# A change to a kernel

A Trainium2 kernel in raw Bass. Each change is traced through the code before it is run; then its result is given, and at the end why.

## The inputs

From the reference program:

~~~python
kernel_name = 'mk_audio_tower_d1_tok_audfeat256_r4_2fc61b'
~~~

The reference program's inputs, by name, type and shape:

~~~text
x: float32 [64, 125, 64]
L0_tok_A_log: float32 [3, 64, 64]
L0_tok_D: float32 [3, 64]
L0_tok_W_dbc: float32 [3, 129, 64]
L0_tok_W_dt: float32 [3, 64, 1]
L0_tok_b_dt: float32 [3, 64]
L0_attn_wqv_w: float32 [1536, 64]
L0_attn_wqv_b: float32 [1536]
L0_attn_wk: float32 [8, 64]
L0_attn_fanin_w: float32 [64, 64]
L0_attn_fanin_b: float32 [64]
L0_ffn_router_w1: float32 [64, 32]
L0_ffn_router_b1: float32 [32]
L0_ffn_router_w2: float32 [32, 6]
L0_ffn_router_b2: float32 [6]
L0_ffn_expert_w1: float32 [6, 64, 64]
L0_ffn_expert_b1: float32 [6, 64]
L0_ffn_expert_w2: float32 [6, 64, 64]
L0_ffn_expert_b2: float32 [6, 64]
L0_ffn_expert_w3: float32 [6, 64, 64]
L0_ffn_expert_b3: float32 [6, 64]
~~~

## The kernel

This version passes the check below. Parts that the changes do not touch are left out, as marked.

~~~python
import concourse.bass as bass
from concourse import mybir
from contextlib import ExitStack
import numpy as np
BATCH, SEQ, D, NS, LAYERS = 64, 125, 64, 64, 3
HB = BATCH // 2
LEN = [SEQ // 4 * 4, SEQ // 4 * 2, SEQ // 4]
CB = [4, 8, 16]
W = CB[0] * LEN[0]
assert all(CB[l] * LEN[l] == W for l in range(LAYERS)) and SEQ // 2 // 2 == SEQ // 4
CH = [HB // CB[l] for l in range(LAYERS)]
BASE = [0, CH[0], CH[0] + CH[1]]
NCH = sum(CH)
PAIRS = D // 2
T = LEN[2]
HALF = HB * T
COLS = HALF // 2
NHP = 4
NE = 6
TT = 4 * T
EPS = 1e-5
def build(nc, d, out):
    F = mybir.dt.float32
    BF = mybir.dt.bfloat16
# ... lines 25 to 27 left out
    AX = mybir.AxisListType
    ctx = ExitStack()
    ssm = ExitStack()
    with ctx:
        def sb(name, shape, dt=F, stack=ctx):
            return stack.enter_context(nc.sbuf_tensor(name, shape, dt))
        def sem(name):
            return ctx.enter_context(nc.semaphore(name))
        h_tok = sb("h_tok", [128, HALF])
        mean_w = sb("mean_w", [128, 128])
        ident = sb("ident", [128, 128])
# ... lines 39 to 44 left out
        key_rows = sb("key_rows", [128, 1])
# ... lines 46 to 50 left out
        b_r2 = sb("b_r2", [TT, NE])
        lower = sb("lower", [TT, 2, NE, NE])
        w_e1 = sb("w_e1", [128, 2, NE // 2, 128])
        b_e1 = sb("b_e1", [128, NE // 2])
        w_e2 = sb("w_e2", [128, NE // 2, 128])
        b_e2 = sb("b_e2", [128, NE // 2])
        w_e3 = sb("w_e3", [128, NE // 2, 128])
        b_e3 = sb("b_e3", [TT, NE * D])
        def sb1(name, shape, dt=F):
            return sb(name, shape, dt, ssm)
        x_l = [sb1("x_l0", [128, CH[0], W]), sb1("x_l1", [128, 2 * CH[1], W // 2]), sb1("x_l2", [128, 2 * CH[2], W // 2])]
        w_ssm = sb1("w_ssm", [128, LAYERS, 3, 128])
        vecs = sb1("vecs", [128, LAYERS, 2])
        a_neg = sb1("a_neg", [128, LAYERS, D])
# ... lines 65 to 75 left out
        skip_w = sb1("skip_w", [128, LAYERS, 128])
        neg_id = sb1("neg_id", [128, 128], BF)
# ... lines 78 to 82 left out
        RA, RH, RG = 8, 8, 8
# ... lines 84 to 88 left out
        ps_dx = ssm.enter_context(nc.psum_tensor("ps_dx", [128, 2, 2, 512], F))
        ps_y = ssm.enter_context(nc.psum_tensor("ps_y", [128, 512], F))
        ps_proj = ssm.enter_context(nc.psum_tensor("ps_proj", [128, 512], F))
        ssm.close()
        w_v = sb("w_v", [128, 2, 4, 256])
        normed = sb("normed", [128, HB, 32])
        h_att = sb("h_att", [128, HALF])
        res = sb("res", [128, HALF])
        cent = sb("cent", [128, HALF])
        sq = sb("sq", [128, HALF])
        rstd = sb("rstd", [128, HALF])
        scores = sb("scores", [128, 2, BATCH, 32])
        scores_t = sb("scores_t", [128, 2, BATCH, 32])
        esum = sb("esum", [128, 2, BATCH])
        qk = ExitStack()
        q_all = sb("q_all", [128, NHP, BATCH * T], F, qk)
        k_all = sb("k_all", [128, NHP, BATCH * T], F, qk)
        RD = 4
        diff = sb("diff", [128, RD, HALF], F, qk)
        dist = sb("dist", [128, RD, HALF], F, qk)
        qk.close()
        vals = ExitStack()
        v_all = sb("v_all", [128, BATCH, 2, 2, D], F, vals)
# ... lines 112 to 117 stand in the diff
        h2 = sb("h2", [128, NE // 2, 2, HALF])
        logit = sb("logit", [TT, 16, NE])
        prob = sb("prob", [TT, 16, NE])
        stat = sb("stat", [TT, 4, 16])
        beats = sb("beats", [TT, 2, 16, NE * NE])
        rank = sb("rank", [TT, 16, NE])
        gate = sb("gate", [TT, 16, NE])
        eo = sb("eo", [TT, 3, NE * D])
        mix = sb("mix", [TT, 16, D])
        fin = sb("fin", [TT, 16, D])
# ... lines 128 to 133 stand in the diff
        delta_bcast = sem("delta_bcast")
        dx_bcast = sem("dx_bcast")
        exp_done = sem("exp_done")
        u_done = sem("u_done")
        scan_done = sem("scan_done")
        prod_done = sem("prod_done")
# ... lines 140 to 150 left out
        weights_loaded = sem("weights_loaded")
# ... lines 152 to 163 left out
        scores_exp = sem("scores_exp")
        pad_zero = sem("pad_zero")
        softmax = sem("softmax")
        v_proj = sem("v_proj")
        v_ready = sem("v_ready")
        o_done = sem("o_done")
# ... lines 170 to 173 left out
        r1_done = sem("r1_done")
        rh_ready = sem("rh_ready")
        r2_done = sem("r2_done")
        route = sem("route")
        route_exp = sem("route_exp")
        e12_done = sem("e12_done")
# ... lines 180 to 185 stand in the diff
        final = sem("final")
        LAG = 7
        PRE = 9
        NDMA = 12 * 16
        A_Z, A_AZ, A_EZ, A_ONEPE, A_LNZ, A_HI, A_MID0, A_LO0, A_MID1, A_LO1 = range(1, 11)
        PER_ACT = 10
        D_SP0, D_LOST, D_DELTA, D_DX = range(1, 5)
        PER_DVE = 4
        def wait(eng, s, v):
            if isinstance(v, int) and v <= 0:
                return
            eng.wait_ge(s, v)
        def flat(t3, l, c):
            return t3[:, c, :] if l == 0 else t3[:, :, :].rearrange("p (c two) n -> p c (two n)", two=2)[:, c, :]
        def schedule(eng, step):
            for l in range(LAYERS):
                last = CH[l] - 1
                step((l, 0, 0), None if l == 0 else (l - 1, CH[l - 1] - 1, 1), (l, 1, 1))
                if last - 1 > 2:
                    with eng.Fori(0, (last - 1) // 2) as pair:
                        c = pair * 2 + 1
                        step((l, c, 1), (l, c - 1, 0), (l, c + 1, 0))
                        step((l, c + 1, 0), (l, c, 1), (l, c + 2, 1))
                elif last > 1:
                    step((l, 1, 1), (l, 0, 0), (l, 2, 0))
                    step((l, 2, 0), (l, 1, 1), (l, 3, 1))
                step((l, last, 1), (l, last - 1, 0), (l + 1, 0, 0) if l + 1 < LAYERS else None)
        TILES = [(hg, t, s, 2 * hg + hp) for hg in range(2) for t in range(T) for s in range(2) for hp in range(2)]
        BY_POOL = [i % 8 in (2, 5, 7) for i in range(len(TILES))]
        BY_DVE = [i % 16 in (1, 6, 11) for i in range(len(TILES))]
        made = [sum(1 for o in BY_POOL[:i + 1] if o == BY_POOL[i]) for i in range(len(TILES))]
        sized = [sum(1 for o in BY_DVE[:i + 1] if o == BY_DVE[i]) for i in range(len(TILES))]
        def wait_diff(eng, i):
            eng.wait_ge(diff_pool if BY_POOL[i] else diff_dve, made[i])
        def wait_dist(eng, i):
            if i >= 0:
                eng.wait_ge(dist_dve if BY_DVE[i] else dist_act, sized[i])
        def batches(t3, s):
            return t3[:, :, :] if s is None else t3[:, 16 * s:16 * s + 16, 0:T]
        LATER = [(mean_w, "mean_w"), (w_q, "w_q"), (b_q, "b_q"), (w_k, "w_k"), (sel_k, "sel_k"),
# ... lines 226 to 231 stand in the diff
            wait_dist(eng, i - RD)
            q = q_all[:, hp, s * HALF:(s + 1) * HALF].rearrange("p (b t) -> p b t", t=T)
            k = k_all[:, hp, s * HALF:(s + 1) * HALF].rearrange("p (b t) -> p b t", t=T)[:, :, t:t + 1].broadcast_to([128, HB, T])
            return engine.tensor_tensor(out=diff[:, i % RD, :].rearrange("p (b t) -> p b t", t=T), in0=q, in1=k, op=ALU.subtract)
# ... lines 236 to 252 stand in the diff
                for i, (piece, n) in enumerate(((hi, A_HI), (mid, A_MID1), (lo, A_LO1))):
                    sp.wait_ge(act_pre, PER_ACT * k + n)
                    for j in range(4):
# ... lines 256 to 261 stand in the diff
            schedule(sp, step)
            sp.wait_ge(y_copy, NCH)
            sp.dma_start(w_v[:], d["w_v"]).then_inc(w_v_loaded, 16)
            sp.wait_ge(final, 1)
            sp.dma_start(out, fin[:]).then_inc(stored, 16)
            sp.wait_ge(stored, 16)
# ... lines 268 to 275 stand in the diff
                    act.wait_ge(act_pre, PER_ACT * k + n)
                if part == 0:
                    wait(act, dve_pre, PER_DVE * k)
                    act.wait_ge(proj_done, 3 * k + 1)
                    nc.scalar.activation(z[:, 0:W], ps_proj[:, 0:W], ACT.Identity, bias=vecs[:, l, 1:2], scale=vecs[:, l, 0:1]).then_inc(act_pre, 1)
                    done(A_Z)
                    nc.scalar.activation(az[:, 0:W], z[:, 0:W], ACT.Abs).then_inc(act_pre, 1)
                elif part == 1:
                    wait(act, u_done, PAIRS * (k - 1))
# ... lines 285 to 287 left out
                    nc.scalar.activation(ez[:, 0:W], az[:, 0:W], ACT.Exp, scale=-1.0).then_inc(act_pre, 1)
                elif part == 2:
# ... lines 290 to 292 left out
                elif part == 3:
                    wait(act, prod_done, PAIRS * (k - 1))
                    act.wait_ge(proj_done, 3 * k + 3)
                    nc.scalar.activation(cmat[:, slot, :], ps_proj[:, 0:W], ACT.Copy).then_inc(proj_evac, 1)
                elif part == 4:
                    wait(act, parts_loaded, NDMA * k)
                    act.wait_ge(dve_pre, PER_DVE * k + D_DX)
                    nc.scalar.activation(hi[:, :, 0:W], src[:, :, 0:W], ACT.Copy).then_inc(act_pre, 1)
                else:
                    which, third = (part - 5) // 2, (part - 5) % 2
                    act.wait_ge(split_done, 4 * k + part - 4)
                    nc.scalar.activation((lo if third else mid)[:, which, 0:W], ps_proj[:, 0:W], ACT.Copy).then_inc(act_pre, 1)
            def finish(l, c, slot):
                k = BASE[l] + c
                act.wait_ge(reduce_done, PAIRS * (k + 1))
                if l < 2:
                    if not (isinstance(k, int) and k == 0):
                        act.wait_ge(pooled, k)
                    nc.scalar.activation(y_sb[:, 0:W], ps_y[:, 0:W], ACT.Copy, scale=0.5).then_inc(y_copy, 1)
# ... lines 312 to 319 stand in the diff
                if isinstance(c, int) and c == 0:
                    act.wait_ge(decay_zero, l + 1)
                for q in range(PAIRS):
                    G = PAIRS * k + q
                    wait(act, scan_done, G - RA + 1)
                    for r in range(2):
# ... lines 326 to 330 left out
                        nc.scalar.activation(dst[:, :, 1:], s[:, :, 1:], ACT.Exp, scale=a_neg[:, l, e:e + 1]).then_inc(exp_done, 1)
# ... lines 332 to 335 left out
            act.wait_ge(const_done, 2)
            schedule(act, step)
            finish(LAYERS - 1, CH[-1] - 1, 1)
            act.wait_ge(weights_loaded, 16 * len(LATER))
            def norm(n):
                for c in range(2):
                    cols = slice(c * COLS, (c + 1) * COLS)
                    act.wait_ge(ln["cent"], 2 * n + c + 1)
                    nc.scalar.activation(sq[:, cols], cent[:, cols], ACT.Square).then_inc(ln["sq"], 1)
                for c in range(2):
                    cols = slice(c * COLS, (c + 1) * COLS)
                    act.wait_ge(ln["eps"], 2 * n + c + 1)
                    nc.scalar.activation(rstd[:, cols], rstd[:, cols], ACT.Sqrt).then_inc(ln["sd"], 1)
            norm(0)
            for i in range(16):
                hp, s, c = i // 4, i // 2 % 2, i % 2
                act.wait_ge(q_proj, i + 1)
                nc.scalar.activation(q_all[:, hp, s * HALF + c * COLS:s * HALF + (c + 1) * COLS], P[:, 4 + i % 4, 0:COLS], ACT.Identity,
                                     bias=b_q[:, hp:hp + 1]).then_inc(q_ready, 1)
            def exps(hg):
                act.wait_ge(dist_used, len(TILES) // 2 * (hg + 1))
                act.wait_ge(pad_zero, 2)
                for i in range(4):
                    s, c = i // 2, i % 2
                    nc.scalar.activation(scores[:, hg, 32 * s + 16 * c:32 * s + 16 * c + 16, 0:T],
                                         P[:, 4 * hg + i, 0:COLS].rearrange("p (b t) -> p b t", t=T), ACT.Exp, scale=-0.125).then_inc(scores_exp, 1)
            for i in range(len(TILES)):
                if not BY_DVE[i]:
                    wait_diff(act, i)
                    wait(act, dist_used, i - RD + 1)
                    nc.scalar.activation(dist[:, i % RD, :], diff[:, i % RD, :], ACT.Abs).then_inc(dist_act, 1)
                if i == len(TILES) // 2 + 8:
                    exps(0)
            exps(1)
            for c in range(2):
                act.wait_ge(o_done, c + 1)
                nc.scalar.activation(sig[:, c, :], P[:, 4 + c, :], ACT.Sigmoid, scale=1.702).then_inc(sig_done, 1)
            norm(1)
            for c in range(2):
                act.wait_ge(r1_done, c + 1)
                nc.scalar.activation(rh[:, c * COLS:(c + 1) * COLS], P[0:64, 4 + c, 0:COLS], ACT.Relu, bias=b_r1[:, 0:1]).then_inc(rh_ready, 1)
            act.wait_ge(route, 3)
# ... lines 378 to 394 stand in the diff
                    dve.wait_ge(act_pre, PER_ACT * k + A_LNZ)
                    nc.vector.scalar_tensor_tensor(out=sp0[:, 0:W], in0=z[:, 0:W], scalar=0.0, in1=lnz[:, 0:W], op0=ALU.max, op1=ALU.add).then_inc(dve_pre, 1)
                    nc.vector.scalar_tensor_tensor(out=lost[:, 0:W], in0=onepe[:, 0:W], scalar=1.0, in1=ez[:, 0:W], op0=ALU.subtract, op1=ALU.subtract).then_inc(dve_pre, 1)
                elif part == 1:
                    dve.wait_ge(dve_pre, PER_DVE * k + D_LOST)
                    nc.vector.tensor_tensor(out=src[:, 0, 0:W], in0=sp0[:, 0:W], in1=lost[:, 0:W], op=ALU.subtract).then_inc(dve_pre, 1)
                else:
                    dve.wait_ge(dve_pre, PER_DVE * k + D_DELTA)
                    nc.vector.tensor_tensor(out=src[:, 1, 0:W], in0=src[:, 0, 0:W], in1=flat(x_l[l], l, c), op=ALU.mult).then_inc(dve_pre, 1)
            AT = {PRE + 6: 0, PRE + 7: 1, PRE + 8: 2}
# ... lines 405 to 411 stand in the diff
                    dve.wait_ge(y_copy, k + 1)
                    pairs = y_sb[:, 0:W].rearrange("p (b t) -> p b t", t=LEN[l])[:, :, 0:2 * LEN[l + 1]].rearrange("p b (t two) -> p b t two", two=2)
                    dst = x_l[l + 1][:, c, :].rearrange("p (b t) -> p b t", t=LEN[l + 1])
                    nc.vector.tensor_tensor(out=dst, in0=pairs[:, :, :, 0], in1=pairs[:, :, :, 1], op=ALU.add).then_inc(pooled, 1)
            def inputs(l, k, slot, q):
                G = PAIRS * k + q
                dve.wait_ge(dx_bcast, G + 1)
                wait(dve, prod_done, G - RH + 1)
                dst = h[:, q % RH, :].rearrange("p (r n) -> p r n", r=2)
                nc.vector.tensor_tensor(out=dst, in0=ps_dx[:, q % 2, :, 0:W], in1=bmat[:, slot, :].unsqueeze(1).broadcast_to([128, 2, W]), op=ALU.mult)\
                  .then_inc(u_done, 1)
            def step(chunk, prev, nxt):
                l, c, slot = chunk
                k = BASE[l] + c
                if isinstance(c, int) and c == 0:
                    wait(dve, scan_done, PAIRS * k)
                    for a in range(RA):
                        dst = decay[:, a, :].rearrange("p (b t) -> p b t", t=LEN[l])[:, :, 0:1]
                        last = nc.vector.memset(dst, 0.0)
# ... lines 431 to 436 stand in the diff
                        inputs(l, k, slot, q + 1)
                    dve.wait_ge(u_done, G + 1)
                    dve.wait_ge(exp_done, 2 * G + 2)
                    nc.vector.tensor_tensor_scan(out=h[:, q % RH, :], data0=decay[:, q % RA, :], data1=h[:, q % RH, :],
                                                 initial=0.0, op0=ALU.mult, op1=ALU.add).then_inc(scan_done, 1)
# ... lines 442 to 445 left out
            dve.wait_ge(const_done, 2)
            schedule(dve, step)
            dve.wait_ge(weights_loaded, 16 * len(LATER))
            def norm(n, x, dst, after):
                for c in range(2):
                    cols = slice(c * COLS, (c + 1) * COLS)
                    dve.wait_ge(ln["mean"], 2 * n + c + 1)
                    nc.vector.tensor_tensor(out=cent[:, cols], in0=x[:, cols], in1=P[:, c, 0:COLS], op=ALU.subtract).then_inc(ln["cent"], 1)
                for c in range(2):
                    cols = slice(c * COLS, (c + 1) * COLS)
                    dve.wait_ge(ln["var"], 2 * n + c + 1)
                    nc.vector.tensor_scalar(out=rstd[:, cols], in0=P[:, 2 + c, 0:COLS], scalar1=EPS, scalar2=None, op0=ALU.add).then_inc(ln["eps"], 1)
                for c in range(2):
                    cols = slice(c * COLS, (c + 1) * COLS)
                    dve.wait_ge(ln["sd"], 2 * n + c + 1)
                    nc.vector.reciprocal(sq[:, cols], rstd[:, cols]).then_inc(ln["rstd"], 1)
                    dve.wait_ge(ln["rstd"], 2 * n + c + 1)
                    nc.vector.tensor_tensor(out=dst(c), in0=cent[:, cols].rearrange("p (b t) -> p b t", t=T),
                                            in1=sq[:, cols].rearrange("p (b t) -> p b t", t=T), op=ALU.mult).then_inc(ln["out"], 1)
            dve.wait_ge(y_copy, NCH)
# ... lines 466 to 471 stand in the diff
                                    in1=normed[:, :, 0:T], op=ALU.add).then_inc(h_ready, 1)
            for hp in range(NHP):
                for i in range(4):
                    dve.wait_ge(k_proj, i + 1)
                    nc.vector.tensor_scalar(out=k_all[:, hp, i * COLS:(i + 1) * COLS], in0=P[:, i, 0:COLS], scalar1=w_k[:, hp:hp + 1], scalar2=None,
# ... lines 477 to 496 stand in the diff
                    wait(dve, dist_used, i - RD + 1)
                    nc.vector.tensor_scalar(out=dist[:, i % RD, :].bitcast(U32), in0=diff[:, i % RD, :].bitcast(U32), scalar1=0x7FFFFFFF, scalar2=None,
                                            op0=ALU.bitwise_and).then_inc(dist_dve, 1)
            for i, tile in enumerate(TILES):
# ... lines 501 to 511 stand in the diff
            for c in range(2):
                dve.wait_ge(sig_done, c + 1)
                nc.vector.tensor_tensor(out=gated[:, 16 * c:16 * c + 16, :].rearrange("p b t -> p (b t)"), in0=P[:, 4 + c, :], in1=sig[:, c, :], op=ALU.mult).then_inc(gated_done, 1)
            dve.wait_ge(h_ready, 1)
            for c in range(2):
                cols = slice(c * COLS, (c + 1) * COLS)
                dve.wait_ge(fan_done, c + 1)
                nc.vector.scalar_tensor_tensor(out=h_att[:, cols], in0=P[:, 6 + c, 0:COLS], scalar=b_fan[:, 0:1], in1=res[:, cols], op0=ALU.add, op1=ALU.add).then_inc(att_done, 1)
            dve.wait_ge(att_done, 2)
            norm(1, h_att, lambda c: f_in[:, c * COLS:(c + 1) * COLS].rearrange("p (b t) -> p b t", t=T), 0)
            link = [0]
            def chained(ins):
                link[0] += 1
                ins.then_inc(route, 1)
                dve.wait_ge(route, link[0])
            def per_expert(v):
                return v.unsqueeze(2).broadcast_to([TT, 16, NE])
            dve.wait_ge(r2_done, 1)
            chained(nc.vector.tensor_tensor(out=logit[:], in0=P[0:TT, 7, 0:96].rearrange("p (k e) -> p k e", e=NE),
                                            in1=b_r2[:, :].unsqueeze(1).broadcast_to([TT, 16, NE]), op=ALU.add))
            chained(nc.vector.reduce_max(stat[:, 0, :], logit[:], AX.X))
            chained(nc.vector.tensor_tensor(out=logit[:], in0=logit[:], in1=per_expert(stat[:, 0, :]), op=ALU.subtract))
            dve.wait_ge(route_exp, 1)
            chained(nc.vector.reduce_sum(stat[:, 1, :], prob[:], AX.X))
            chained(nc.vector.reciprocal(stat[:, 2, :], stat[:, 1, :]))
            chained(nc.vector.tensor_tensor(out=prob[:], in0=prob[:], in1=per_expert(stat[:, 2, :]), op=ALU.mult))
            for n, op in ((0, ALU.is_ge), (1, ALU.is_gt)):
                for e in range(NE):
                    chained(nc.vector.tensor_tensor(out=beats[:, n, :, e * NE:(e + 1) * NE], in0=prob[:], in1=prob[:, :, e:e + 1].broadcast_to([TT, 16, NE]), op=op))
                chained(nc.vector.tensor_tensor(out=beats[:, n, :, :], in0=beats[:, n, :, :], in1=lower[:, n, :, :].rearrange("p a b -> p (a b)").unsqueeze(1).broadcast_to([TT, 16, NE * NE]), op=ALU.mult))
            chained(nc.vector.tensor_tensor(out=beats[:, 0, :, :], in0=beats[:, 0, :, :], in1=beats[:, 1, :, :], op=ALU.add))
            chained(nc.vector.reduce_sum(rank[:].rearrange("p k e -> p (k e)"), beats[:, 0, :, :].rearrange("p k (i j) -> p (k i) j", j=NE), AX.X))
            chained(nc.vector.tensor_scalar(out=rank[:], in0=rank[:], scalar1=2.0, scalar2=None, op0=ALU.is_lt))
            dve.wait_ge(route_exp, 2)
# ... lines 546 to 570 stand in the diff
            dve.wait_ge(mixed, 16)
            for c in range(2):
                for s in range(2):
                    def tiles(t3):
                        return t3[:, 8 * c:8 * c + 8, :].rearrange("p (k s) (j l) -> p s k j l", s=2, j=4)[:, s, :, :, :]
                    last = nc.vector.tensor_tensor(out=tiles(fin), in0=tiles(mix), in1=P[0:TT, c, :].rearrange("p (k j s l) -> p s k j l", k=4, j=4, s=2)[:, s, :, :, :], op=ALU.add)
            last.then_inc(final, 1)
        @block.gpsimd
        def _(pool):
            def step(chunk, prev, nxt):
# ... lines 581 to 583 left out
                for q in range(PAIRS):
                    G = PAIRS * k + q
                    pool.wait_ge(scan_done, G + 1)
                    wait(pool, reduce_done, G - RG + 1)
                    nc.gpsimd.tensor_tensor(out=g[:, q % RG, :].rearrange("p (r n) -> p r n", r=2), in0=h[:, q % RH, :].rearrange("p (r n) -> p r n", r=2),
                                            in1=cmat[:, slot, :].unsqueeze(1).broadcast_to([128, 2, W]), op=ALU.mult).then_inc(prod_done, 1)
            schedule(pool, step)
            pool.wait_ge(k_ready, 16)
            pool.wait_ge(q_ready, 16)
# ... lines 593 to 601 stand in the diff
                k = BASE[l] + c
                cols = HALVES[half]
                if part < 3:
                    if part == 0:
                        if l > 0:
                            pe.wait_ge(pooled, BASE[l - 1] + 2 * c + 2)
                        wait(pe, act_pre, PER_ACT * k)
                    elif part == 1:
# ... lines 610 to 612 left out
                    last = nc.tensor.matmul(ps_proj[:, cols], w_ssm[:, l, (2, 0, 1)[part], :], flat(x_l[l], l, c)[:, cols], start=True, stop=True)
                    if half:
                        last.then_inc(proj_done, 1)
                elif part in (3, 5):
                    which = (part - 3) // 2
                    pe.wait_ge(act_pre, PER_ACT * k + (A_LO0 if which else A_HI))
                    pe.wait_ge(proj_evac, 2 * k + 2)
                    nc.tensor.matmul(ps_proj[:, cols], ident[:], src[:, which, cols], start=(half == 0), stop=False, skip_group_check=True)
                    last = nc.tensor.matmul(ps_proj[:, cols], neg_id[:], hi[:, which, cols], start=False, stop=True, skip_group_check=True)
                    if half:
                        last.then_inc(split_done, 1)
                elif half:
                    which = (part - 4) // 2
                    pe.wait_ge(act_pre, PER_ACT * k + (A_MID1 if which else A_MID0))
                    for cols in HALVES:
# ... lines 628 to 636 stand in the diff
                    if q == 0:
                        wait(pe, y_copy, BASE[l] + c)
                    cols = HALVES[q]
                    nc.tensor.matmul(ps_y[:, cols], skip_w[:, l, :], flat(x_l[l], l, c)[:, cols], start=(q == 0), stop=False, skip_group_check=True)
                for r in range(2):
                    j = (2 * q + r) % 4
                    last = nc.tensor.matmul(ps_y[32 * j:32 * j + 32, 0:W], sel_red[:, q // 2, :], g[:, q % RG, r * W:(r + 1) * W],
                                            start=False, stop=(q // 2 == 15), tile_position=(0, 32 * j), skip_group_check=True)
                last.then_inc(reduce_done, 1)
            AT = {PRE: (0, 0), PRE + 1: (0, 1), PRE + 3: (1, 0), PRE + 4: (1, 1), PRE + 6: (2, 0), PRE + 7: (2, 1), PRE + 10: (3, 0), PRE + 11: (3, 1),
                  PRE + 13: (4, 1), PRE + 15: (5, 0), PRE + 16: (5, 1), PRE + 18: (6, 1)}
            def step(chunk, prev, nxt):
                l, c, slot = chunk
# ... lines 650 to 655 stand in the diff
                    for r in range(2):
                        last = nc.tensor.matmul(ps_dx[:, q % 2, r, 0:W], sel_bc[:, el, :], parts[:, slot, (2 * q + r) % 4, 1, :], start=True, stop=True)
                    last.then_inc(dx_bcast, 1)
                    for r in range(2):
                        wait(pe, exp_done, 2 * G + r - 1)
                        nc.tensor.matmul(ps_delta[:, r, 0:W], sel_bc[:, el, :], parts[:, slot, (2 * q + r) % 4, 0, :], start=True, stop=True).then_inc(delta_bcast, 1)
                    if q >= LAG:
                        reduce(l, c, slot, q - LAG)
                    elif prev:
# ... lines 665 to 668 left out
            for q in range(PAIRS - LAG, PAIRS):
                reduce(LAYERS - 1, CH[-1] - 1, 1, q)
            pe.wait_ge(weights_loaded, 16 * len(LATER))
            def norm(n, x, ready, count):
                for c in range(2):
                    pe.wait_ge(ready, count)
                    nc.tensor.matmul(P[:, c, 0:COLS], mean_w[:], x[:, c * COLS:(c + 1) * COLS], start=True, stop=True).then_inc(ln["mean"], 1)
                for c in range(2):
                    pe.wait_ge(ln["sq"], 2 * n + c + 1)
                    nc.tensor.matmul(P[:, 2 + c, 0:COLS], mean_w[:], sq[:, c * COLS:(c + 1) * COLS], start=True, stop=True).then_inc(ln["var"], 1)
            norm(0, h_tok, y_copy, NCH)
            pe.wait_ge(ln["out"], 2)
            for i in range(4):
                s, c = i // 2, i % 2
                nc.tensor.matmul(P[:, i, 0:COLS], sel_k[:, s, :], normed[:, 16 * c:16 * c + 16, 0:T], start=True, stop=True).then_inc(k_proj, 1)
            for i in range(16):
                hp, s, c = i // 4, i // 2 % 2, i % 2
                wait(pe, q_ready, i - 3)
                nc.tensor.matmul(P[:, 4 + i % 4, 0:COLS], w_q[:, s, hp, :], normed[:, 16 * c:16 * c + 16, 0:T], start=True, stop=True).then_inc(q_proj, 1)
            pe.wait_ge(k_ready, 16)
            for i, (hg, t, s, hp) in enumerate(TILES):
                if i == len(TILES) // 2:
# ... lines 691 to 693 left out
                for c in range(2):
                    last = nc.tensor.matmul(P[lo_row:lo_row + 64, 4 * hg + 2 * s + c, 0:COLS], sel_key[:, t, :], dist[:, i % RD, c * COLS:(c + 1) * COLS],
                                            start=(t == 0), stop=(t == T - 1), tile_position=(0, lo_row))
                last.then_inc(dist_used, 1)
            pe.wait_ge(w_v_loaded, 16)
            pe.wait_ge(pad_zero, 1)
            pe.wait_ge(scores_exp, 4)
            for i in range(32):
                wait(pe, v_ready, i - 3)
                for b in (2 * i, 2 * i + 1):
                    for h4 in range(4):
# ... lines 705 to 721 stand in the diff
            norm(1, h_att, att_done, 2)
            pe.wait_ge(ln["out"], 4)
            for c in range(2):
                nc.tensor.matmul(P[0:64, 4 + c, 0:COLS], w_r1[:], f_in[:, c * COLS:(c + 1) * COLS], start=True, stop=True).then_inc(r1_done, 1)
            pe.wait_ge(rh_ready, 2)
# ... lines 727 to 745 stand in the diff
    f = np.float32
    e = np.arange(D)
    def chan(a):
        a = np.asarray(a)
        return np.repeat(a.reshape(4, 1, 16, *a.shape[1:]), 2, axis=1).reshape(128, *a.shape[1:])
    half_of = np.repeat(np.tile(np.arange(2), 4), 16)
    o = {}
    x = np.asarray(i["x"]).reshape(2, HB, SEQ, 4, 16)[:, :, :LEN[0]]
    o["x"] = np.ascontiguousarray(x.transpose(3, 0, 4, 1, 2).reshape(128, HB * LEN[0]))
    w = np.zeros((128, LAYERS, 3, 128), f)
    for l in range(LAYERS):
        wd = np.asarray(i["L0_tok_W_dbc"][l])
        for s in range(2):
            rows = half_of == s
            for part, block in ((0, wd[1:65]), (1, wd[65:129])):
                w[rows, l, part, 64 * s:64 * s + 64] = chan(block.T)[rows]
            w[np.ix_(rows, [l], [2], rows)] = chan(wd[0])[rows][:, None, None, None]
    o["w_ssm"] = w
    v = np.zeros((128, LAYERS, 2), f)
    o["skip_w"] = np.zeros((128, LAYERS, 128), f)
    for l in range(LAYERS):
# ... lines 767 to 769 left out
    o["vecs"] = v
    al = np.asarray(i["L0_tok_A_log"]).transpose(2, 0, 1)
    o["a_log"] = np.concatenate([al, al], axis=0)
    wq = np.asarray(i["L0_attn_wqv_w"]).reshape(3, 4, 2, D, D)
    o["w_q"] = np.zeros((128, 2, NHP, 128), f)
    o["w_v"] = np.zeros((128, 2, 4, 2, 2, D), f)
    wv = np.asarray(i["L0_attn_wqv_w"]).reshape(3, 2, 4, D, D)[1:]
    o["w_e1"] = np.zeros((128, 2, NE // 2, 128), f)
    o["w_r1"] = np.zeros((128, 2, 32), f)
    o["w_fan"] = np.zeros((2, D, 128), f)
    for s in range(2):
        rows = half_of == s
        o["w_q"][rows, s] = chan(wq[0].transpose(3, 0, 1, 2).reshape(D, NHP, 128))[rows]
        o["w_v"][rows, s] = chan(wv.transpose(4, 2, 0, 1, 3))[rows]
        o["w_e1"][rows, s] = chan(np.asarray(i["L0_ffn_expert_w1"]).transpose(1, 0, 2).reshape(D, NE // 2, 128))[rows]
# ... lines 785 to 792 left out
    bv = np.asarray(i["L0_attn_wqv_b"]).reshape(3, 2, 4, 1, D)[1:].transpose(2, 3, 0, 1, 4)
    o["b_v"] = np.broadcast_to(bv, (4, 32, 2, 2, D)).reshape(128, 256)
    o["b_fan"] = chan(i["L0_attn_fanin_b"])[:, None]
    o["b_r1"] = np.tile(np.asarray(i["L0_ffn_router_b1"]), 2)[:, None]
    o["w_r2"] = np.zeros((2, 32, 2, NE), f)
# ... lines 798 to 800 left out
    o["b_r2"] = np.broadcast_to(np.asarray(i["L0_ffn_router_b2"]), (TT, NE))
    for n in (2, 3):
        w = np.zeros((2, D, NE // 2, 2, D), f)
# ... lines 804 to 808 left out
    o["b_e3"] = np.broadcast_to(np.asarray(i["L0_ffn_expert_b3"]).reshape(1, NE * D), (TT, NE * D))
    return o
def constants():
    f = np.float32
    o = {}
    s = np.zeros((2, 64, 16, 2, 16), f)
# ... lines 815 to 818 left out
    o["neg_id"] = -np.eye(128, dtype=f).astype(np.dtype("bfloat16"))
    b = np.zeros((3, 2, 16, 16, 2, 64), f)
# ... lines 821 to 825 left out
    chan_of = (np.arange(4)[:, None, None] * 16 + np.zeros((1, 2, 1), int) + np.arange(16)).reshape(128)
    o["mean_w"] = ((half_of[:, None] == half_of[None, :]) / D).astype(f)
    o["ident"] = np.eye(128, dtype=f)
    o["sel_k"] = np.stack([((half_of == s)[:, None] & (chan_of[:, None] == np.tile(np.arange(D), 2)[None, :])) for s in range(2)], axis=1).astype(f)
    k = np.zeros((2, D, T, 2, 32), f)
# ... lines 831 to 834 left out
    o["key_rows"] = (np.arange(128) % 32 < T).astype(f)[:, None]
    own, other = np.meshgrid(np.arange(NE), np.arange(NE), indexing="ij")
    o["lower"] = np.broadcast_to(np.stack([other < own, other > own]).astype(f), (TT, 2, NE, NE))
    return o
def kernel(**inputs):
# ... lines 840 to 845 left out
    out = nc.dram_tensor("out", (TT, 16, D), _mybir.dt.float32, kind="ExternalOutput").ap()
    build(nc, d, out)
    r = _run(nc, [{"in_" + k: a for k, a in arrays.items()}], core_ids=[0])
    o = r.results[0]["out"].reshape(4, T, 8, 2, D)
    return np.ascontiguousarray(o.transpose(3, 2, 0, 1, 4).reshape(BATCH, T, D))
~~~

## The check

Each version is built for the chip and then run in the instruction-level simulator with its race detector on. The run must end, and the outputs must be finite and agree with the reference within bounds. A version can fail by a data race, a semaphore race, a deadlock, NaN or inf, wrong values, a read of memory that it has not written, or a refusal by the build. The simulator fills memory that was never written with NaN and refuses most reads of bytes that still belong to an earlier tile. The race detector takes semaphore waits and drains, with what follows from them, as order. Queue order serves between TensorE's matmuls and transposes, except in the row-tile case below; on another engine it does not order a compute instruction's write after an earlier compute instruction's read, whatever the distance. It also counts as data races, when nothing orders them, two engines on one PSUM bank and 32-partition quadrant, reads included; two matmuls from different row tiles of one tiling mode into one bank and quadrant; and two Pool instructions in which different Q7 cores both read or both write the same 16 partitions, the cores being counted from each operand's start partition. A wait on an engine's compute instruction covers its earlier compute instructions. Most reads of SBUF or PSUM bytes last written under another tensor's name are refused, padding included.

## Change 1, to the kernel above

~~~diff
--- before.py
+++ after.py
@@ -112,6 +112,7 @@
         sig = sb("sig", [128, 2, 512], F, vals)
         gated = sb("gated", [128, HB, 32], F, vals)
         vals.close()
+        zeros = sb("zeros", [128, 512])
         f_in = sb("f_in", [128, HALF])
         rh = sb("rh", [64, HALF])
         h1 = sb("h1", [128, NE // 2, 2, HALF])
@@ -128,6 +129,9 @@
         P = ctx.enter_context(nc.psum_tensor("P", [128, 8, 512], F))
         x_first = sem("x_first")
         x_rest = sem("x_rest")
+        proj_loaded = sem("proj_loaded")
+        split_loaded = sem("split_loaded")
+        a_loaded = sem("a_loaded")
         w_loaded = sem("w_loaded")
         a_exp = sem("a_exp")
         const_done = sem("const_done")
@@ -180,6 +184,7 @@
         e12_relu = sem("e12_relu")
         e3_done = sem("e3_done")
         e3_used = sem("e3_used")
+        gates_ready = sem("gates_ready")
         mixing = sem("mixing")
         mixed = sem("mixed")
         back = sem("back")
@@ -226,6 +231,8 @@
                  (b_v, "b_v"), (sel_key, "sel_key"), (key_rows, "key_rows"), (w_fan, "w_fan"), (b_fan, "b_fan"), (w_r1, "w_r1"),
                  (b_r1, "b_r1"), (w_r2, "w_r2"), (b_r2, "b_r2"), (lower, "lower"), (w_e1, "w_e1"), (b_e1, "b_e1"), (w_e2, "w_e2"),
                  (b_e2, "b_e2"), (w_e3, "w_e3"), (b_e3, "b_e3")]
+        HIDDEN = [(s, c, layer, pair) for s in range(2) for c in range(2) for layer in range(2) for pair in range(NE // 2)]
+        LAST = [(s, k // 4, k, 2 * k + s) for s in range(2) for k in range(8)]
         block = ctx.enter_context(nc.Block())
         def difference(engine, eng, i, tile):
             hg, t, s, hp = tile
@@ -236,17 +243,14 @@
         @block.sync
         def _(sp):
             sp.dma_start(x_l[0][:, 0, :], d["x"][:, 0:W]).then_inc(x_first, 16)
-            sp.dma_start(w_ssm[:], d["w_ssm"]).then_inc(w_loaded, 16)
-            sp.dma_start(vecs[:], d["vecs"]).then_inc(w_loaded, 16)
+            sp.dma_start(w_ssm[:, 0, :, :], d["w_ssm"][:, 0, :, :]).then_inc(proj_loaded, 16)
+            sp.dma_start(vecs[:], d["vecs"]).then_inc(proj_loaded, 16)
+            sp.dma_start(neg_id[:], d["neg_id"]).then_inc(split_loaded, 16)
+            sp.dma_start(ident[:], d["ident"]).then_inc(split_loaded, 16)
+            sp.dma_start(a_neg[:], d["a_log"]).then_inc(a_loaded, 16)
             sp.dma_start(sel_bc[:], d["sel_bc"]).then_inc(w_loaded, 16)
-            sp.dma_start(a_neg[:], d["a_log"]).then_inc(w_loaded, 16)
             sp.dma_start(sel_red[:], d["sel_red"]).then_inc(w_loaded, 16)
             sp.dma_start(skip_w[:], d["skip_w"]).then_inc(w_loaded, 16)
-            sp.dma_start(neg_id[:], d["neg_id"]).then_inc(w_loaded, 16)
-            sp.dma_start(ident[:], d["ident"]).then_inc(w_loaded, 16)
-            sp.dma_start(x_l[0][:, 1:CH[0], :], d["x"][:, W:].rearrange("p (c n) -> p c n", n=W)).then_inc(x_rest, 16)
-            for tile, name in LATER:
-                sp.dma_start(tile[:], d[name]).then_inc(weights_loaded, 16)
             def load_parts(l, c, slot):
                 k = BASE[l] + c
                 wait(sp, dx_bcast, PAIRS * (k - 1))
@@ -256,6 +260,10 @@
                         sp.dma_start(parts[32 * i:32 * i + 32, slot, j, :, 0:W], piece[32 * j:32 * j + 32, :, 0:W])\
                           .then_inc(parts_loaded, 16)
             load_parts(0, 0, 0)
+            sp.dma_start(x_l[0][:, 1:CH[0], :], d["x"][:, W:].rearrange("p (c n) -> p c n", n=W)).then_inc(x_rest, 16)
+            sp.dma_start(w_ssm[:, 1:LAYERS, :, :], d["w_ssm"][:, 1:LAYERS, :, :]).then_inc(x_rest, 16)
+            for tile, name in LATER:
+                sp.dma_start(tile[:], d[name]).then_inc(weights_loaded, 16)
             def step(chunk, prev, nxt):
                 if nxt:
                     load_parts(*nxt)
@@ -268,8 +276,6 @@
         @block.scalar
         def _(act):
             act.preload_act_table_set("natural_log_exp_and_others")
-            act.wait_ge(const_done, 1)
-            nc.scalar.activation(a_neg[:], a_neg[:], ACT.Exp).then_inc(a_exp, 1)
             def prelude(l, c, slot, part):
                 k = BASE[l] + c
                 def done(n):
@@ -312,8 +318,12 @@
                 else:
                     nc.scalar.activation(h_tok[:, c * W:(c + 1) * W], ps_y[:, 0:W], ACT.Copy).then_inc(y_copy, 1)
             AT = {PRE + 1: 0, PRE + 4: 1, PRE + 5: 2, PRE + 7: 3, PRE + 9: 4, PRE + 12: 5, PRE + 14: 6, PRE + 17: 7, PRE + 19: 8}
+            act.wait_ge(proj_loaded, 32)
             for part in range(9):
                 prelude(0, 0, 0, part)
+                if part == 3:
+                    act.wait_ge(const_done, 1)
+                    nc.scalar.activation(a_neg[:], a_neg[:], ACT.Exp).then_inc(a_exp, 1)
             def step(chunk, prev, nxt):
                 l, c, slot = chunk
                 k = BASE[l] + c
@@ -378,17 +388,14 @@
             nc.scalar.activation(prob[:], logit[:], ACT.Exp).then_inc(route_exp, 1)
             act.wait_ge(route, 6)
             nc.scalar.activation(gate[:], prob[:], ACT.Exp).then_inc(route_exp, 1)
-            for i in range(24):
-                layer, pair, s, c = i // 12, i // 4 % 3, i // 2 % 2, i % 2
+            for i, (s, c, layer, pair) in enumerate(HIDDEN):
                 act.wait_ge(e12_done, i + 1)
                 nc.scalar.activation((h2 if layer else h1)[:, pair, s, c * COLS:(c + 1) * COLS], P[:, i % 4, 0:COLS], ACT.Relu,
                                      bias=(b_e2 if layer else b_e1)[:, pair:pair + 1]).then_inc(e12_relu, 1)
         @block.vector
         def _(dve):
-            dve.wait_ge(w_loaded, 128)
-            nc.vector.tensor_scalar(out=a_neg[:], in0=a_neg[:], scalar1=80.0, scalar2=None, op0=ALU.min).then_inc(const_done, 1)
-            dve.wait_ge(a_exp, 1)
-            nc.vector.tensor_scalar(out=a_neg[:], in0=a_neg[:], scalar1=-1.0, scalar2=None, op0=ALU.mult).then_inc(const_done, 1)
+            dve.wait_ge(a_loaded, 16)
+            nc.vector.tensor_scalar(out=a_neg[:], in0=a_neg[:], scalar1=88.0, scalar2=None, op0=ALU.min).then_inc(const_done, 1)
             def prelude(l, c, slot, part):
                 k = BASE[l] + c
                 if part == 0:
@@ -405,7 +412,8 @@
             dve.wait_ge(x_first, 16)
             for part in range(3):
                 prelude(0, 0, 0, part)
-            dve.wait_ge(x_rest, 16)
+            dve.wait_ge(a_exp, 1)
+            nc.vector.tensor_scalar(out=a_neg[:], in0=a_neg[:], scalar1=-1.0, scalar2=None, op0=ALU.mult).then_inc(const_done, 1)
             def finish(l, c, slot):
                 if l < 2:
                     k = BASE[l] + c
@@ -431,6 +439,8 @@
                     last.then_inc(decay_zero, 1)
                 dve.wait_ge(proj_evac, 2 * k + 1)
                 inputs(l, k, slot, 0)
+                if isinstance(k, int) and k == 0:
+                    dve.wait_ge(x_rest, 32)
                 for q in range(PAIRS):
                     G = PAIRS * k + q
                     if q + 1 < PAIRS:
@@ -466,6 +476,7 @@
             dve.wait_ge(reduce_done, PAIRS * NCH)
             nc.vector.memset(normed[:, :, T:32], 0.0).then_inc(pad_zero, 1)
             nc.vector.memset(scores[:, :, :, T:32], 0.0).then_inc(pad_zero, 1)
+            nc.vector.memset(zeros[:], 0.0).then_inc(pad_zero, 1)
             norm(0, h_tok, lambda c: normed[:, 16 * c:16 * c + 16, 0:T], 0)
             dve.wait_ge(ln["out"], 2)
             nc.vector.tensor_tensor(out=res[:, :].rearrange("p (b t) -> p b t", t=T), in0=h_tok[:, :].rearrange("p (b t) -> p b t", t=T),
@@ -477,20 +488,24 @@
                                             op0=ALU.mult).then_inc(k_ready, 1)
             dve.wait_ge(k_ready, 16)
             dve.wait_ge(q_ready, 16)
-            def soft(hg):
-                dve.wait_ge(scores_exp, 4 * (hg + 1))
+            def soft(hg, n):
                 sc = scores[:, hg, :, :]
-                nc.vector.reduce_sum(esum[:, hg, :], sc, AX.X).then_inc(softmax, 1)
-                dve.wait_ge(softmax, 6 * hg + 1)
-                nc.vector.tensor_scalar(out=esum[:, hg, :], in0=esum[:, hg, :], scalar1=1.0, scalar2=None, op0=ALU.add).then_inc(softmax, 1)
-                dve.wait_ge(softmax, 6 * hg + 2)
-                nc.vector.reciprocal(esum[:, hg, :], esum[:, hg, :]).then_inc(softmax, 1)
-                dve.wait_ge(softmax, 6 * hg + 3)
-                nc.vector.tensor_scalar(out=esum[:, hg, :], in0=esum[:, hg, :], scalar1=key_rows[:, 0:1], scalar2=None, op0=ALU.mult).then_inc(softmax, 1)
-                dve.wait_ge(softmax, 6 * hg + 4)
-                nc.vector.tensor_tensor(out=sc, in0=sc, in1=esum[:, hg, :].unsqueeze(2).broadcast_to([128, BATCH, 32]), op=ALU.mult).then_inc(softmax, 1)
-                dve.wait_ge(softmax, 6 * hg + 5)
-                nc.vector.transpose(scores_t[:, hg, :, :].rearrange("p b t -> p (b t)"), sc.rearrange("p b t -> p (b t)")).then_inc(softmax, 1)
+                if n == 0:
+                    dve.wait_ge(scores_exp, 4 * (hg + 1))
+                    ins = nc.vector.reduce_sum(esum[:, hg, :], sc, AX.X)
+                else:
+                    dve.wait_ge(softmax, 6 * hg + n)
+                if n == 1:
+                    ins = nc.vector.tensor_scalar(out=esum[:, hg, :], in0=esum[:, hg, :], scalar1=1.0, scalar2=None, op0=ALU.add)
+                elif n == 2:
+                    ins = nc.vector.reciprocal(esum[:, hg, :], esum[:, hg, :])
+                elif n == 3:
+                    ins = nc.vector.tensor_scalar(out=esum[:, hg, :], in0=esum[:, hg, :], scalar1=key_rows[:, 0:1], scalar2=None, op0=ALU.mult)
+                elif n == 4:
+                    ins = nc.vector.tensor_tensor(out=sc, in0=sc, in1=esum[:, hg, :].unsqueeze(2).broadcast_to([128, BATCH, 32]), op=ALU.mult)
+                elif n == 5:
+                    ins = nc.vector.transpose(scores_t[:, hg, :, :].rearrange("p b t -> p (b t)"), sc.rearrange("p b t -> p (b t)"))
+                ins.then_inc(softmax, 1)
             def size(i):
                 if i >= 0 and BY_DVE[i]:
                     wait_diff(dve, i)
@@ -501,11 +516,12 @@
                 if not BY_POOL[i]:
                     difference(nc.vector, dve, i, tile).then_inc(diff_dve, 1)
                 size(i - 1)
-                if i == len(TILES) // 2 + 24:
-                    soft(0)
+                if i in range(len(TILES) // 2 + 24, len(TILES) // 2 + 30):
+                    soft(0, i - len(TILES) // 2 - 24)
             size(len(TILES) - 1)
-            soft(1)
             for i in range(32):
+                if i % 4 == 2 and i // 4 < 6:
+                    soft(1, i // 4)
                 dve.wait_ge(v_proj, i + 1)
                 nc.vector.tensor_tensor(out=v_all[:, 2 * i:2 * i + 2, :, :, :].rearrange("p b f g w -> p b (f g w)"), in0=P[:, i % 4, :].rearrange("p (b n) -> p b n", b=2),
                                         in1=b_v[:, :].unsqueeze(1).broadcast_to([128, 2, 256]), op=ALU.add).then_inc(v_ready, 1)
@@ -546,25 +562,16 @@
             chained(nc.vector.tensor_tensor(out=gate[:], in0=gate[:], in1=rank[:], op=ALU.mult))
             chained(nc.vector.reduce_sum(stat[:, 3, :], gate[:], AX.X))
             chained(nc.vector.reciprocal(stat[:, 0, :], stat[:, 3, :]))
-            chained(nc.vector.tensor_tensor(out=gate[:], in0=gate[:], in1=per_expert(stat[:, 0, :]), op=ALU.mult))
-            def experts(v):
-                return v.rearrange("p (e o) -> p e o", e=NE)
-            def weigh(i):
-                dve.wait_ge(e3_used, i + 1)
-                nc.vector.tensor_tensor(out=experts(eo[:, i % 3, :]), in0=experts(eo[:, i % 3, :]), in1=gate[:, i, :].unsqueeze(2).broadcast_to([TT, NE, D]),
-                                        op=ALU.mult).then_inc(mixing, 1)
+            nc.vector.tensor_tensor(out=gate[:], in0=gate[:], in1=per_expert(stat[:, 0, :]), op=ALU.mult).then_inc(gates_ready, 1)
             def collect(i):
                 dve.wait_ge(mixing, i + 1)
-                nc.vector.reduce_sum(mix[:, i, :], eo[:, i % 3, :].rearrange("p (e o) -> p o e", e=NE), AX.X).then_inc(mixed, 1)
+                nc.vector.reduce_sum(mix[:, LAST[i][3], :], eo[:, i % 3, :].rearrange("p (e o) -> p o e", e=NE), AX.X).then_inc(mixed, 1)
             for i in range(16):
                 dve.wait_ge(e3_done, i + 1)
                 wait(dve, mixed, i - 2)
                 nc.vector.tensor_tensor(out=eo[:, i % 3, :], in0=P[0:TT, 4 + i % 3, 0:NE * D], in1=b_e3[:], op=ALU.add).then_inc(e3_used, 1)
-                if i:
-                    weigh(i - 1)
                 if i > 1:
                     collect(i - 2)
-            weigh(15)
             collect(14)
             collect(15)
             dve.wait_ge(back, 8)
@@ -593,9 +600,14 @@
             for i, tile in enumerate(TILES):
                 if BY_POOL[i]:
                     difference(nc.gpsimd, pool, i, tile).then_inc(diff_pool, 1)
+            pool.wait_ge(gates_ready, 1)
+            for i in range(16):
+                pool.wait_ge(e3_used, i + 1)
+                v = eo[:, i % 3, :].rearrange("p (e o) -> p e o", e=NE)
+                nc.gpsimd.tensor_tensor(out=v, in0=v, in1=gate[:, LAST[i][3], :].unsqueeze(2).broadcast_to([TT, NE, D]), op=ALU.mult).then_inc(mixing, 1)
         @block.tensor
         def _(pe):
-            pe.wait_ge(w_loaded, 128)
+            pe.wait_ge(proj_loaded, 32)
             pe.wait_ge(x_first, 16)
             HALVES = (slice(0, W // 2), slice(W // 2, W))
             def project(l, c, slot, part, half):
@@ -628,9 +640,11 @@
                         last = nc.tensor.matmul(ps_proj[:, cols], neg_id[:], mid[:, which, cols], start=False, stop=True, skip_group_check=True)
                     last.then_inc(split_done, 1)
             for part in range(7):
+                if part == 3:
+                    pe.wait_ge(split_loaded, 32)
                 for half in range(2):
                     project(0, 0, 0, part, half)
-            pe.wait_ge(x_rest, 16)
+            pe.wait_ge(w_loaded, 48)
             def reduce(l, c, slot, q):
                 pe.wait_ge(prod_done, PAIRS * (BASE[l] + c) + q + 1)
                 if q < 2:
@@ -650,6 +664,8 @@
                 k = BASE[l] + c
                 pe.wait_ge(parts_loaded, NDMA * (k + 1))
                 for q in range(PAIRS):
+                    if isinstance(k, int) and k == 0 and q == PRE:
+                        pe.wait_ge(x_rest, 32)
                     G = PAIRS * k + q
                     el = q // 2
                     wait(pe, u_done, G - 1)
@@ -705,17 +721,21 @@
                         last = nc.tensor.matmul(P[32 * h4:32 * h4 + 32, i % 4, 256 * (b % 2):256 * (b % 2) + 256], normed[:, b % HB, :], w_v[:, b // HB, h4, :],
                                                 start=True, stop=True, tile_position=(0, 32 * h4))
                 last.then_inc(v_proj, 1)
+            pe.wait_ge(pad_zero, 3)
             pe.wait_ge(softmax, 12)
             pe.wait_ge(scores_exp, 8)
             pe.wait_ge(v_ready, 32)
-            for b32 in range(HB):
-                for s in range(2):
-                    b = s * HB + b32
+            for c in range(2):
+                nc.tensor.matmul(P[:, 4 + c, :], ident[:], zeros[:], start=True, stop=False, skip_group_check=True)
+                for first in range(16 * c, 16 * c + 16, 8):
                     for n, (f, hg) in enumerate(((0, 0), (0, 1), (1, 0), (1, 1))):
-                        last = nc.tensor.matmul(P[64 * s:64 * s + 64, 4 + b32 // 16, 32 * (b32 % 16):32 * (b32 % 16) + 32], v_all[:, b, f, hg, :],
-                                                (scores if f else scores_t)[:, hg, b, :], start=(n == 0), stop=(n == 3), tile_position=(0, 64 * s))
-                if b32 % 16 == 15:
-                    last.then_inc(o_done, 1)
+                        for b32 in range(first, first + 8):
+                            for s in range(2):
+                                b = s * HB + b32
+                                last = nc.tensor.matmul(P[64 * s:64 * s + 64, 4 + c, 32 * (b32 % 16):32 * (b32 % 16) + 32], v_all[:, b, f, hg, :],
+                                                        (scores if f else scores_t)[:, hg, b, :], start=False, stop=(n == 3), tile_position=(0, 64 * s),
+                                                        skip_group_check=True)
+                last.then_inc(o_done, 1)
             for c in range(2):
                 pe.wait_ge(gated_done, c + 1)
                 nc.tensor.matmul(P[:, 6 + c, 0:COLS], w_fan[:], gated[:, 16 * c:16 * c + 16, 0:T], start=True, stop=True).then_inc(fan_done, 1)
@@ -727,19 +747,22 @@
             for k in range(8):
                 last = nc.tensor.matmul(P[0:TT, 7, 2 * NE * k:2 * NE * (k + 1)], rh[:, TT * k:TT * (k + 1)], w_r2[:], start=True, stop=True)
             last.then_inc(r2_done, 1)
-            for i in range(24):
-                layer, pair, s, c = i // 12, i // 4 % 3, i // 2 % 2, i % 2
-                cols = slice(c * COLS, (c + 1) * COLS)
-                wait(pe, e12_relu, max(i - 3, i - 11 if layer else 0))
-                nc.tensor.matmul(P[:, i % 4, 0:COLS], w_e2[:, pair, :] if layer else w_e1[:, s, pair, :], h1[:, pair, s, cols] if layer else f_in[:, cols],
-                                 start=True, stop=True).then_inc(e12_done, 1)
-            pe.wait_ge(e12_relu, 24)
-            for i in range(16):
-                k, s = i // 2, i % 2
+            def last_layer(i):
+                s, c, k, _ = LAST[i]
+                pe.wait_ge(e12_relu, 6 * (i // 4 + 1))
                 wait(pe, e3_used, i - 2)
                 for pair in range(NE // 2):
                     last = nc.tensor.matmul(P[0:TT, 4 + i % 3, 128 * pair:128 * pair + 128], h2[:, pair, s, TT * k:TT * (k + 1)], w_e3[:, pair, :], start=True, stop=True)
                 last.then_inc(e3_done, 1)
+            for i, (s, c, layer, pair) in enumerate(HIDDEN):
+                cols = slice(c * COLS, (c + 1) * COLS)
+                wait(pe, e12_relu, i - 2 if layer else i - 3)
+                nc.tensor.matmul(P[:, i % 4, 0:COLS], w_e2[:, pair, :] if layer else w_e1[:, s, pair, :], h1[:, pair, s, cols] if layer else f_in[:, cols],
+                                 start=True, stop=True).then_inc(e12_done, 1)
+                if i >= 6 and i % 6 >= 2:
+                    last_layer(4 * (i // 6 - 1) + i % 6 - 2)
+            for n in range(12, 16):
+                last_layer(n)
             for k in range(8):
                 nc.tensor.transpose(P[0:TT, k // 4, 128 * (k % 4):128 * (k % 4) + 128], h_att[:, TT * k:TT * (k + 1)], ident[:]).then_inc(back, 1)
 def lay_out(i):
~~~

### Trace

1. Hunks in order.
   - `zeros = sb("zeros", [128, 512])` after `vals.close()`: 2048 B per partition.
   - Semaphores `proj_loaded`, `split_loaded`, `a_loaded`, `gates_ready`.
   - Tables `HIDDEN` (24 entries) and `LAST` (16 entries).
   - SP: loads split over the new semaphores. The rest of `x`, layers 1 and 2 of `w_ssm`, and `LATER` move after `load_parts(0, 0, 0)`.
   - ACT: waits `proj_loaded`; the Exp of `a_neg` moves after part 3; the hidden relus follow `HIDDEN`.
   - DVE: `a_neg` clamp at 88, second multiply later, `x_rest` at 32, memset of `zeros`, `soft` in six stages, weighing removed, `collect` through `LAST`.
   - Pool: weighing of `eo`.
   - PE: new startup waits; attention output in banks 4 and 5 started by a zero matmul; experts interleaved in banks 0-3 and 4-6.

2. Startup, SP against PE. PE waits `proj_loaded` 32 (layer 0 of `w_ssm`, `vecs`) and `x_first` 16, which covers parts 0-2. Part 3 uses `ident` and `neg_id`, after `split_loaded` 32. Can SP block in `load_parts(0, 0, 0)` before something PE needs? It waits `act_pre` up to A_LO1, which needs parts 0-6 and the clamp and Exp of `a_neg`, and their inputs are issued earlier. No cycle.

3. PE then waits `w_loaded` 48 = `sel_bc`, `sel_red`, `skip_w`. Chunk 1 and the later `w_ssm` layers are first used at q = PRE = 9, behind `pe.wait_ge(x_rest, 32)`. `reduce(..., 0)` at q = 7 reads chunk 0 of `x_l0` only. DVE waits `x_rest` 32 before its q loop. Each of these shared semaphores is waited at its full total.

4. `a_neg`. DVE clamps after `a_loaded` 16 (`const_done` 1), ACT waits 1 and runs Exp (`a_exp` 1), DVE waits that and negates (`const_done` 2), and both engines wait 2 before `schedule`. DVE's preludes need ACT parts 0-2, which are issued before the Exp; ACT part 4 comes after the Exp and needs only DVE's preludes. exp(88) is about 1.7e38, finite in fp32. Closed.

5. `soft`. Stage n of group 0 runs at tiles half+24 to half+29, and `exps(0)` is issued on ACT at half+8, so no cycle arises. Group 1 runs at v-loop i = 2, 6, ..., 22. Stage 0 waits `scores_exp` 8, whose source banks 4-7 are not touched by the v loop's banks 0-3. Stage n waits `softmax` 6+n, which counts the previous stage. The total is 12, as PE waits. Closed.

6. Experts. Layer-1 entry i needs relu i-3, so count i-2: matches. Layer-0 reuse of bank i%4 needs count i-3: matches. `last_layer(0)` comes at i = 8 and waits `e12_relu` 6; middle, i = 14 gives n = 4 and waits 12; last, n = 15 waits 24. Columns 124k for k = 0..3 lie in c = 0 (496 wide). Bank 4+i%3 is reused after `e3_used` i-2. The transposes into banks 0 and 1 follow the wait for 24. Closed.

7. Pool weighing. It waits `gates_ready` 1 and `e3_used` i+1. DVE rewrites slot i%3 after `mixed` i-2, that is after `collect(i-3)`, which waited `mixing` i-2. At i = 3 DVE waits `mixed` 1, produced in trip 2 after `mixing` 1. No cycle. All operands are SBUF, as Pool requires. `mix` and `gate` both use index 2k+s. Closed.

8. Zero matmul flags. `start=True` on P[:, 4+c, :] with `ident` covers all 512 columns and 128 partitions, so every bit is set and the later `start=False` matmuls add. Bank 4 is free, since `scores_exp` 8 is waited. ACT reads bank 4 only after `o_done` 1, while PE has moved to bank 5. Structurally sound if `zeros` holds zeros.

9. Where does `zeros` lie? `ssm.close()`, `qk.close()` and `vals.close()` free space that the next `sb` calls take. `q_all` is the first tensor opened after `esum`; after `qk.close()`, `v_all` is the first at the same point; after `vals.close()`, `zeros` is. So `zeros` starts at the base of both `q_all` and `v_all`, before `f_in`. `v_all` takes 64\*2\*2\*64\*4 = 65536 B per partition; its batches 0 and 1 take 2\*256\*4 = 2048 B, exactly the extent of `zeros`.

10. Who writes those bytes, in time order?
   - DVE: `nc.vector.memset(zeros[:], 0.0).then_inc(pad_zero, 1)`, before `norm(0)`.
   - ACT: `q_all[:, hp, s * HALF + c * COLS: ...]`. At i = 0 it writes bytes 0-1983 of that base; i = 1 goes on from 1984. This is ordered after the memset through `ln["out"]` and `q_proj`.
   - DVE at v-loop i = 0: `v_all[:, 0:2, ...]`, bytes 0-2047, `v_ready` 1.
   No later memset of `zeros` exists.

11. The read: PE waits `pad_zero` 3, `softmax` 12, `scores_exp` 8, `v_ready` 32, then `nc.tensor.matmul(P[:, 4 + c, :], ident[:], zeros[:], ...)`. All writes above are ordered before it, so this is not a race. The bytes were last written under the name `v_all`, so the read is refused. `pad_zero` shows only that the memset once ran. Even without the refusal, identity times `v_all` of batches 0 and 1 would be added to the output.

12. Could placement avoid this? With the `sb` calls in this order, an allocator that does not reuse freed space would keep them apart. The use of three closed stacks, with `w_v` loaded only after `y_copy` NCH, shows a kernel written for reuse. An earlier hole is not visible: the permanent tensors follow one another and the freed areas are the top of the stack.

13. Does the 2048 B shift of the later tensors harm? `f_in` and the rest move up. `eo` starts at offset 64000 and `mix` at 68608, over the end of `v_all`, `sig` and `gated`, whose last readers are behind `fan_done`, waited by DVE. `fin` ends at 76800, below the 95232 B of the `qk` group. No space problem.

14. Was the memset early against the state-space tensors under it? It stands after waits on `y_copy` NCH and `reduce_done` PAIRS\*NCH, beside the `scores` memset. Some tensors there are in left-out lines, but those waits cover the scan, product and reduce chains. No earlier fault is shown.

15. Weighing. Startup, softmax, experts and Pool weighing close. The certain fault on every schedule is the zero matmul's read of `zeros` after `v_all` took its bytes. The forecast is a refused read of memory that holds another tensor's data.

Verdict before the run: it reads memory that it has not written, or goes out of bounds (chance of passing: 4 in 100).

### Result

The version produced NaN or inf.

~~~text
NonfiniteError: dt.float32@ps_delta_set+1:[[1024, 128], [124, 4], [1, 123]]_scaled_and_biased has 186 nonfinite elements, 0.29535060975609756%
~~~

## Trying a fix

The message names the scaled input, before the function, of an activation on `ps_delta`. It covers 128 partitions, 4 sequences and 123 positions, so layer 0; 186 of 62976 values are 0.295 per cent. The product is delta times `scale=a_neg[:, l, e:e + 1]`. The change clamps `a_log` at 88.0 instead of 80.0. exp(88) is 1.65e38, finite as step 4 says, but any delta above about 2.06 takes the product past 3.4e38. Inputs above 80 are likely, since they are not printed. Clamping at 80.0 gives 5.5e34 and leaves room for delta up to about 6100, while Exp of the negative product is still 0. The run stopped before attention, so the fault of steps 9 to 11 stands too: `zeros` needs bytes outside `v_all`, hence a place before `q_all`.

~~~diff
--- before.py
+++ after.py
@@ -101,4 +101,5 @@
         scores_t = sb("scores_t", [128, 2, BATCH, 32])
         esum = sb("esum", [128, 2, BATCH])
+        zeros = sb("zeros", [128, 512])
         qk = ExitStack()
         q_all = sb("q_all", [128, NHP, BATCH * T], F, qk)
@@ -113,5 +114,4 @@
         gated = sb("gated", [128, HB, 32], F, vals)
         vals.close()
-        zeros = sb("zeros", [128, 512])
         f_in = sb("f_in", [128, HALF])
         rh = sb("rh", [64, HALF])
@@ -396,5 +396,5 @@
         def _(dve):
             dve.wait_ge(a_loaded, 16)
-            nc.vector.tensor_scalar(out=a_neg[:], in0=a_neg[:], scalar1=88.0, scalar2=None, op0=ALU.min).then_inc(const_done, 1)
+            nc.vector.tensor_scalar(out=a_neg[:], in0=a_neg[:], scalar1=80.0, scalar2=None, op0=ALU.min).then_inc(const_done, 1)
             def prelude(l, c, slot, part):
                 k = BASE[l] + c
~~~

The 80.0 bound restores the headroom for delta. `zeros` keeps its address and its memset, while `q_all` and `v_all` move 2048 bytes up, so nothing overwrites the zeros before either matmul reads them. The `qk` group then ends about 162700 bytes after `w_v` starts, plus roughly 28000 for the earlier tensors, likely within the usable space. Later tensors regain their former offsets against `v_all`. The remaining risk is a hidden fault in the rearranged attention or expert phases. Chance of passing: 85 in 100.

The patched version passed the check.

The run confirms the patched version as a whole; it was not run on a chip. The patch cures the overflow and gives up only the looser clamp of the change. The move of `zeros` answers a fault that no run showed, and no run tested that edit alone. "Inputs above 80 are likely, since they are not printed" is too weak: 80.0 and 88.0 differ only for such inputs, so some exceed 80.

## Why change 1 failed

The rule that decides is the check's: a nonfinite scaled value stops the run, whatever the function would make of it. Before the change, the bound of 80.0 kept the scale small enough for the product to stay in fp32.

The Trainium skill's ScalarE page gives Exp of -Inf as 0, measured, with that test applied after the affine. A chip would therefore write decay 0, the right limit, so for this fault only the checker objects (not run).

The trace in hindsight. The forecast before the change was wrong: the run stopped in the state-space part, before the attention read of `zeros`.

Step 4 is false in closing on "finite in fp32", since it tests the scale and not the product. Step 14's "No earlier fault is shown" holds of the placement of the memset alone; read of the whole state-space part it is false, for the Exp with `scale=a_neg` comes earlier. Step 15 is false in saying that startup closes and in forecasting the refused read. Step 3's "first used at q = PRE = 9" is false for the later `w_ssm` layers: layer 1 is first projected during the last chunk of layer 0.

Steps 9 to 12 name a second fault that the code supports, resting on reuse of closed stacks; no run showed it. The patched version lacks it, with `zeros` placed before `qk`. Step 14 leaned on left-out lines.

To carry over. When a clamp before an Exp is raised and the result serves as an activation's scale, multiply the largest scale by the largest streamed value and compare with fp32's maximum; a finite scale alone does not close the check.
